# A change to a kernel

A Trainium2 kernel in raw Bass. Each change is traced through the code before it is run; then its result is given, and at the end why.

## The inputs

From the reference program:

~~~python
kernel_name = 'mk_gnn_resnorm_d4_gnn_r8_bb7d9e'
~~~

The reference program's inputs, by name, type and shape:

~~~text
x: float32 [1250, 512]
src: int32 [21250]
dst: int32 [21250]
edge_type_2: int32 [21250]
L0_gnn_W: float32 [512, 512]
L0_gnn_b: float32 [512]
L0_gnn_gamma: float32 [512]
L0_gnn_beta: float32 [512]
L1_gnn_W_self1: float32 [512, 512]
L1_gnn_W_neigh1: float32 [512, 512]
L1_gnn_b1: float32 [512]
L1_gnn_W_self2: float32 [512, 512]
L1_gnn_W_neigh2: float32 [512, 512]
L1_gnn_b2: float32 [512]
L2_gnn_basis1: float32 [30, 512, 512]
L2_gnn_att1: float32 [2, 30]
L2_gnn_gate_w1: float32 [2, 512, 1]
L2_gnn_root1: float32 [512, 512]
L2_gnn_bias1: float32 [512]
L2_gnn_basis2: float32 [30, 512, 512]
L2_gnn_att2: float32 [2, 30]
L2_gnn_gate_w2: float32 [2, 512, 1]
L2_gnn_root2: float32 [512, 512]
L2_gnn_bias2: float32 [512]
L3_gnn_W1: float32 [512, 512]
L3_gnn_b1: float32 [512]
L3_gnn_W2: float32 [512, 512]
L3_gnn_b2: float32 [512]
~~~

## The kernel

This version passes the check below. Parts that the changes do not touch are left out, as marked.

~~~python
import concourse.bass as bass
from concourse import mybir
from contextlib import ExitStack
import numpy as np
N, D, E = 1250, 512, 21250
REL, BASES = 2, 30
P = 128
NT = -(-N // P)
NP = NT * P
LAST = N - (NT - 1) * P
KT = D // P
WIN = 64
NWIN = NP // WIN
CHUNKS = 170
PAD = 4000
OH = 4
LEAST = 3
# ... lines 18 to 28 stand in the diff
]
# ... lines 30 to 40 stand in the diff
    with ctx:
        def sb(name, shape, dt):
            return ctx.enter_context(nc.sbuf_tensor(name, shape, dt))
        def sem(name):
            return ctx.enter_context(nc.semaphore(name))
        A = sb("A", [P, REL, NT, NP], f16)
        AT = sb("AT", [P, NT, NP], f16)
        S = sb("S", [P, NT, D], f32)
        S16 = S[:, :, :].bitcast(f16)
        Zraw = sb("Zraw", [P, REL * 2 * NT * D], f16)
        Z = Zraw[:, :].rearrange("p (r h t d) -> p r h t d", r=REL, h=2, t=NT)
        hT = sb("hT", [P, 2, 2, D], f16)
        W = sb("W", [P, 3, 2, KT, D], f16)
        acc = sb("acc", [P, REL, KT, D], f32)
        stage = sb("stage", [P, KT, D], f32)
        w1 = sb("w1", [P, 2, D], f32)
        w2 = sb("w2", [P, 2, D], f32)
        xr = sb("xr", [P, 2, D], f32)
        bias = sb("bias", [P, D], f32)
# ... lines 60 to 65 stand in the diff
        rdeg = sb("rdeg", [P, NT], f32)
        dinv = sb("dinv", [P, NT], f32)
# ... lines 68 to 74 stand in the diff
        gin = sb("gin", [P, 2], f32)
        gmax = sb("gmax", [P, 2], f32)
# ... lines 77 to 80 left out
        s_in = sb("s_in", [P, NU], f32)
# ... lines 82 to 84 left out
        stt = sb("stt", [P, 2, 6], f32)
        mv = sb("mv", [P, NT, 2], f32)
        mvr = sb("mvr", [P, 2, 2], f32)
# ... lines 88 to 90 left out
        rsl = sb("rsl", [P, NT], f32)
# ... lines 92 to 103 left out
        zview = carver(Zraw[:, :])
# ... lines 105 to 113 left out
        HC = CHUNKS // 2
# ... lines 115 to 121 left out
        rngr = wview(4 * 2 * NWIN).bitcast(f32)
        w_st = zview(4 * NWIN).bitcast(f32)
# ... lines 124 to 131 stand in the diff
            return x_first[:, t, :] if t < 5 else x_next[:, t - 5, :] if t < 9 else xr[:, 1, :]
        T = ctx.enter_context(nc.psum_tensor("T", [P, 2, D], f32))
        Dp = ctx.enter_context(nc.psum_tensor("Dp", [P, 2, 3, D], f32))
        Df = Dp[:, :, :, :].rearrange("p a j d -> p a (j d)")
        LN = [u for u in range(NU) if UNITS[u]["ln"]]
        e_src, e_dst, e_typ, e_row, e_x = (sem(n) for n in ("e_src", "e_dst", "e_typ", "e_row", "e_x"))
# ... lines 138 to 144 stand in the diff
        s_tbl = sem("s_tbl")
        s_oh = sem("s_oh")
# ... lines 147 to 150 left out
        s_ate = sem("s_ate")
        s_xin, s_xmax, s_s0 = sem("s_xin"), sem("s_xmax"), sem("s_s0")
        s_gin = sem("s_gin")
# ... lines 154 to 160 stand in the diff
        s_gw = sem("s_gw")
        s_bn = sem("s_bn")
# ... lines 163 to 166 left out
        s_whi = sem("s_whi")
        s_wlo = sem("s_wlo")
# ... lines 169 to 188 stand in the diff
        s_gt, s_gz = sem("s_gt"), sem("s_gz")
        s_xl = {u: [sem(f"s_xl{u}_{j}") for j in range(2)] for u in LN[1:]}
        s_xst = {u: [sem(f"s_xst{u}_{j}") for j in range(2)] for u in LN}
# ... lines 192 to 197 stand in the diff
        def wait(eng, s, n):
            if not isinstance(n, int) or n > 0:
                eng.wait_ge(s, n)
# ... lines 201 to 203 left out
        def tiles(eng, body, hook=None):
# ... lines 205 to 212 left out
            pair("loop", 3)
            if hook:
                hook("after", 3, 1)
            pair("P4", 4)
# ... lines 217 to 223 stand in the diff
                n = counts.get(place, 0)
                if n:
                    loop = 2 if place == "loop" else 1
                    schedule(phase, place, "basis", (L, b, n), loop)
                    b += n * loop
                weights(phase, place)
            return b
# ... lines 231 to 237 stand in the diff
                return
            mats, u = UNITS[u + 1]["mats"], u + 1
            mx, first, rest = WHERE[u - 1]
            half = (len(mats) + 1) // 2
            for m, name in enumerate(mats):
                if place == mx and name[:3] != "acc":
                    schedule(phase, place + "+", "max", (u, m))
            for m, name in enumerate(mats):
                if place == (first if m < half else rest) and name[:3] != "acc":
# ... lines 247 to 270 stand in the diff
        def window_range(eng, w):
            word = eng.value_load(tbl[0:1, ds(w, 1)], min_val=0, max_val=(NWIN * CHUNKS // 2 << 16) - 1)
            why = "packed so, from values clamped there"
            first = nc.s_assert_within(eng.snap(word & 255), 0, CHUNKS - 2 * LEAST, skip_runtime_bounds_check_because=why)
            pairs = nc.s_assert_within(eng.snap((word >> 8) & 255), LEAST, CHUNKS // 2, skip_runtime_bounds_check_because=why)
            return first, pairs, eng.snap(word >> 16)
        def planned_bases(phase, place, p, j, step):
            for kind, what, g in plan.get((phase, place), []):
                L, b0_, count = what
# ... lines 280 to 286 left out
        def _(sp):
            sp.dma_start(dstr[0:HC, :, :], dst_r).then_inc(e_row, 16)
# ... lines 289 to 299 stand in the diff
                    sp.wait_ge(s_own[u - 1], NT)
# ... lines 301 to 340 stand in the diff
                    sp.dma_start(out[ds(t * P, P), :], w1[:, j, :]).then_inc(s_xst[NU - 1][j], 16)
            tiles(sp, store)
            for j in range(2):
                sp.wait_ge(s_xst[NU - 1][j], 8 * NT)
        @block.gpsimd
        def _(pool):
# ... lines 347 to 353 left out
            pool.iota(code, [[1, REL], [2, WIN]], base=0, channel_multiplier=0, **kw).then_inc(s_const, 1)
            pool.iota(iota_n, [[1, NP]], base=0, channel_multiplier=0, **kw).then_inc(s_const, 1)
            pool.memset(ident[:, :], 0.0).then_inc(s_pch, 1)
            pool.wait_ge(s_pch, 1)
            pool.affine_select(out=ident[:, :], in_=ident[:, :], compare_op=ALU.not_equal, fill=1.0, base=0,
                               pattern=[[-1, P]], channel_multiplier=1).then_inc(s_const, 1)
            pool.wait_ge(s_rng, 1)
# ... lines 361 to 368 stand in the diff
            def low_weights(u, m):
                for h in range(2):
                    n = halves_split(u - 1) + 2 * m + h
                    of_acc = UNITS[u]["mats"][m][:3] == "acc"
# ... lines 373 to 380 left out
            def weight_work(u, place, j):
                mats = UNITS[u + 1]["mats"]
                mx, first, rest = WHERE[u]
                half = (len(mats) + 1) // 2
                if j == 1 and place == mx:
                    reduce_weights(u + 1)
                for m in range(len(mats)):
                    if j == 1 and place == (first if m < half else rest):
                        low_weights(u + 1, m)
            pool.wait_ge(s_xin, 1)
            pool.partition_all_reduce(xmax[:, :], xin[:, :], P, RMAX).then_inc(s_xmax, 1)
# ... lines 392 to 399 stand in the diff
                    pool.wait_ge(ready, t + 1)
                    wait(pool, done, t)
                    pool.tensor_tensor(total[0:rows, :], total[0:rows, :], src[0:rows, :], ALU.add).then_inc(done, 1)
                weight_work(0, {1: "P0", 3: "P1", NT - 1: "after"}.get(t), 1)
# ... lines 404 to 412 left out
        def _(pe):
            def pair_product(ready, slot, j, start, stop):
                pe.wait_ge(s_oh, ready)
                for q in range(2):
                    for c in range(0, NP, D):
                        w = min(D, NP - c)
                        last = nc.tensor.matmul(Df[:, j, c:c + w], oh_dst[:, ds(slot * (2 * P) + q * P, P)],
# ... lines 420 to 422 left out
            def window(w, j):
                _, pairs, base = window_range(pe, w)
                wait(pe, s_wev, w * 2 - 2)
                pair_product(base + 1, pe.snap(base & (OH - 1)), j, True, False)
                with pe.Fori(1, pairs - 1) as i:
                    pair_product(base + i + 1, pe.snap((base + i) & (OH - 1)), j, False, False)
                pair_product(base + pairs, pe.snap((base + pairs + (OH - 1)) & (OH - 1)), j, False, True)
                pe.wait_ge(s_win, w + 1)
# ... lines 431 to 467 stand in the diff
                            last = nc.tensor.matmul(T[:, h, k * P:(k + 1) * P],
                                                    S16[:, ds(t, 1), h * D + k * P:h * D + (k + 1) * P]
                                                    .rearrange("p a c -> p (a c)"), ident[:, :], start=True, stop=True)
                    last.then_inc(s_t, 1)
                def dense(t, j):
# ... lines 473 to 533 left out
        def _(act):
            def window_out(w, j, t):
                act.wait_ge(s_win, w + 1)
                for r in range(REL):
                    nc.scalar.activation(A[WIN * j:WIN * (j + 1), r, ds(t, 1), :],
                                         Dp[WIN * r:WIN * (r + 1), j, :, :].rearrange("p j d -> p (j d)")[:, 0:NP],
                                         ACT.Copy, accum_out=dg[WIN * j:WIN * (j + 1), r, ds(t, 1)]).then_inc(s_wev, 1)
            def turned_out(t, g):
# ... lines 542 to 556 stand in the diff
            def high_weights(u, m, g):
                of_acc = UNITS[u]["mats"][m][:3] == "acc"
# ... lines 559 to 561 left out
                for h in range(2):
# ... lines 563 to 565 left out
                    nc.scalar.activation(source[h], source[h], ACT.Copy, scale=sW[:, u:u + 1]).then_inc(s_wsc, 1)
                for h in range(2):
                    act.wait_ge(s_wsc, n + h + 1)
                    nc.scalar.activation(W[:, m, 0, 2 * h:2 * h + 2, :], source[h], ACT.Copy).then_inc(s_whi, 1)
            def weight_work(u, place, j):
                mats = UNITS[u + 1]["mats"]
                _, first, rest = WHERE[u]
# ... lines 573 to 589 stand in the diff
                split_x(t)
            tile_out(NT - 2)
# ... lines 592 to 599 left out
            for u, unit in enumerate(UNITS):
                nz = unit["nz"]
                def hT_out(t, j, u=u):
                    act.wait_ge(s_t, t + (NT * u + 1))
                    wait(act, s_d, t + (NT * u - 1))
                    nc.scalar.activation(hT[:, j, :, :], T[:, :, :], ACT.Copy).then_inc(s_hT, 1)
                def load_residual(t, j):
                    act.dma_start(xr[:, j, :], xres[ds(t * P, P), :]).then_inc(s_xl[u][j], 16)
# ... lines 608 to 625 stand in the diff
                        load_residual(t + 2, j)
                def z_out(t, j):
# ... lines 628 to 634 left out
                    for r in range(nz):
                        if u == 0:
                            scale = zsc0[:, ds(t, 1)]
                        elif nz == 2:
                            scale = zsc[:, r, ds(t, 1)]
                        else:
                            scale = 2.0 ** -unit["zexp"]
                        nc.scalar.activation(Z[:, r, 0, ds(t, 1), :], Dp[:, j, r:r + 1, :], ACT.Copy,
                                             scale=scale).then_inc(s_zhi[u], 1)
# ... lines 644 to 646 left out
                if nz == 2:
                    hT_out(1, 1)
                    act.wait_ge(s_gl, 3 * NT * (u - 2))
                    nc.scalar.activation(gate[:, :, :], glog[:, :, :], ACT.Sigmoid,
                                         scale=i_in[:, u:u + 1]).then_inc(s_gt, 1)
# ... lines 652 to 662 left out
                def relu_step(t, j):
# ... lines 664 to 674 stand in the diff
                    act.wait_ge(b_c, t + 1)
                    wait(act, b_q, t - 1)
                    nc.scalar.activation(w1[:, j:j + 1, :], S[:, ds(t, 1), :], ACT.Square).then_inc(b_sq, 1)
                    wait(act, s_dout, t)
# ... lines 679 to 691 left out
                else:
# ... lines 693 to 698 left out
                    act.dma_start(xr[0:LAST, 1, :], x[9 * P:N, :]).then_inc(s_xa[1], 16)
                    act.wait_ge(b_vr, 1)
# ... lines 701 to 712 stand in the diff
                        if t == 3:
# ... lines 714 to 717 left out
        def _(dve):
# ... lines 719 to 730 left out
            for g in range(2):
# ... lines 732 to 734 left out
                for q in range(2):
                    part = rng[0:HC, q * NWIN:(q + 1) * NWIN]
                    last = v.scalar_tensor_tensor(part, fl[0:HC, NWIN:2 * NWIN], cid[0:HC, 2 * q + g:2 * q + g + 1],
# ... lines 738 to 742 left out
            dve.wait_ge(e_src, 16)
# ... lines 744 to 749 stand in the diff
            link(v.tensor_tensor(w_n, rngr[:, NWIN:2 * NWIN], w_st, ALU.subtract))
            link(v.tensor_scalar(w_n, w_n, float(2 * LEAST), 1.0, ALU.max, ALU.add))
# ... lines 752 to 764 left out
            def windows(w0, w1_):
                with dve.Fori(w0, w1_) as w:
                    first, pairs, base = window_range(dve, w)
                    with dve.Fori(0, pairs) as i:
# ... lines 769 to 778 left out
                        for q in range(2):
                            last = v.tensor_scalar(oh_src[:, ds(slot * (2 * NP) + q * NP, NP)], iota_n,
# ... lines 781 to 788 left out
            def weights_max(u, gs):
                k = 0
# ... lines 791 to 797 stand in the diff
                        continue
                    for q in range(KT):
                        dve.wait_ge(st_full[q], 16 * (gs[m] + 1))
                        v.tensor_reduce(mcol[:, k:k + 1], stage[:, q, :], AX.X, ALU.max,
                                        apply_absolute_value=True).then_inc(st_free[q], 1)
                        k += 1
                dve.wait_ge(st_free[KT - 1], gs[m] + 1)
                v.tensor_reduce(mw[:, u % 2:u % 2 + 1], mcol[:, 0:k], AX.X, ALU.max).then_inc(s_mw, 1)
            def scales(u):
# ... lines 807 to 819 left out
                if unit["nz"] and not unit["ln"]:
# ... lines 821 to 823 left out
                    else:
                        g = 1 if u == 3 else 0
                        dve.wait_ge(s_gmax, 1)
                        link(v.tensor_scalar(tmpc[:, 2:3], gmax[:, g:g + 1], 1.0, float(D), ALU.add, ALU.mult))
                        link(v.tensor_tensor(tmpc[:, 2:3], tmpc[:, 2:3], mwg[:, u:u + 1], ALU.mult))
                    link(v.tensor_tensor(tmpc[:, 3:4], tmpc[:, 2:3], mb[:, :], ALU.add))
# ... lines 830 to 838 stand in the diff
                        part = acc[:, r, q, :]
                        a = att[:, r, ds(b, 1)]
                        if isinstance(b, int) and b == 0:
                            last = v.tensor_scalar(part, stage[:, q, :], a, None, ALU.mult)
                        else:
                            last = v.scalar_tensor_tensor(part, stage[:, q, :], a, part, ALU.mult, ALU.add)
                    last.then_inc(st_free[q], 1)
            def planned(phase, place, p, j):
                planned_bases(phase, place, p, j, basis_step)
                kind, u = phase
# ... lines 849 to 877 left out
            link(v.tensor_scalar(zsc0[:, :], dinv[:, :], 2.0 ** -UNITS[0]["zexp"], None, ALU.mult))
            assert chain[0] == Z_SCALED, chain[0]
            link(v.tensor_scalar(aggc[:, 0, :], dinv[:, :], ownc[:, 0:1], 2.0 ** UNITS[0]["zexp"], ALU.mult, ALU.mult))
            for u, unit in enumerate(UNITS):
                nz = unit["nz"]
                def z_low(t, j):
                    if u == 0:
                        scale = zsc0[:, ds(t, 1)]
                    elif nz == 2:
                        scale = zsc[:, 0, ds(t, 1)]
                    else:
                        scale = 2.0 ** -unit["zexp"]
# ... lines 890 to 892 left out
                    if nz == 2:
                        dve.wait_ge(s_zhi[u], t * nz + 2)
                        v.scalar_tensor_tensor(Z[:, 1, 1, ds(t, 1), :], Dp[:, j, 1:2, :], zsc[:, 1, ds(t, 1)],
                                               Z[:, 1, 0, ds(t, 1), :], ALU.mult, ALU.subtract).then_inc(s_zlp[u], 1)
                    if unit["own"] is not None:
                        o = unit["own"]
                        v.scalar_tensor_tensor(S[:, ds(t, 1), :], Dp[:, j, o:o + 1, :], ownc[:, u:u + 1],
                                               bias[:, :].rearrange("p (a d) -> p a d", a=1),
                                               ALU.mult, ALU.add).then_inc(s_own[u], 1)
                def low_part(t, j):
# ... lines 903 to 915 stand in the diff
                    v.reciprocal(rs[:, ds(t, 1)], sd[:, ds(t, 1)]).then_inc(s_rs, 1)
                    dve.wait_ge(s_rs, t * 2 + (2 * before + 1))
# ... lines 918 to 926 stand in the diff
                    for r in range(REL):
                        wait(dve, s_gl, t * 3 + (3 * NT * (u - 2) + r))
                        v.tensor_tensor_reduce(out=products, in0=operand[:, j, :], in1=gw[:, r, :], scale=1.0,
                                               scalar=0.0, op0=ALU.mult, op1=ALU.add,
                                               accum_out=glr[:, j, r:r + 1]).then_inc(s_gl, 1)
                    dve.wait_ge(s_gl, t * 3 + (3 * NT * (u - 2) + 2))
                    v.tensor_copy(glog[:, :, ds(t, 1)], glr[:, j, :]).then_inc(s_gl, 1)
# ... lines 934 to 940 stand in the diff
                        if u == 3:
                            if not (isinstance(t, int) and t < 2):
                                dve.wait_ge(s_gl, t * 3 + (3 * NT - 3))
                    c = aggc[:, u, ds(t, 1)] if u in (1, 2) else aggc[:, u, 0:1]
                    v.scalar_tensor_tensor(w1[:, j:j + 1, :], Dp[:, j, 2:3, :], c, S[:, ds(t, 1), :],
                                           ALU.mult, ALU.add).then_inc(s_pre[u], 1)
                    first = isinstance(t, int) and t == 0
# ... lines 948 to 957 left out
                    if not first:
                        low_part(t - 1, 1 - j)
                def join_residual(t, j, op):
# ... lines 961 to 967 stand in the diff
                                           ALU.mult, ALU.add).then_inc(s_own[u], 1)
# ... lines 969 to 976 stand in the diff
                def normalize_last(t, j):
                    tile_moved(dve, s_xst[u], t - 2, j)
                    normalize(t, j, 1.0, w2[:, j:j + 1, :])
                def conv_step(t, j):
                    dve.wait_ge(s_agg[0], t + 1)
                    v.scalar_tensor_tensor(S[:, ds(t, 1), :], Dp[:, j, 2:3, :], aggc[:, 0, ds(t, 1)],
                                           b0b.rearrange("p (a d) -> p a d", a=1), ALU.mult, ALU.add).then_inc(b_h, 1)
# ... lines 984 to 997 left out
                    v.tensor_scalar(zsc[:, :, :], gate[:, :, :], 2.0 ** -unit["zexp"], None, ALU.mult).then_inc(s_gz, 1)
# ... lines 999 to 1003 left out
                tiles(dve, z_low, lambda place, p, j: planned(("dense", u), place, p, j))
# ... lines 1005 to 1010 left out
                tiles(dve, conv_step if u == 0 else after_agg, lambda place, p, j: planned(("agg", u), place, p, j))
# ... lines 1012 to 1027 left out
                def shift_tile(t):
                    dve.wait_ge(b_n1, t + 1)
                    v.tensor_tensor(w1[:, t % 2, :], w1[:, t % 2, :], mean, ALU.add).then_inc(b_n2, 1)
                def join_tile(t):
# ... lines 1032 to 1042 stand in the diff
                    join_tile(t - 1)
                join_tile(NT - 1)
                dve.wait_ge(s_sd0, 1)
                link(v.reciprocal(rs[:, :], sd[:, :]))
                link(v.tensor_scalar(rsl[:, :], rs[:, :], LN_SCALE, None, ALU.mult))
# ... lines 1048 to 1056 stand in the diff
_OUTS = [((N, D), "float32")]
def kernel(**inputs):
# ... lines 1059 to 1068 left out
    lay = {
# ... lines 1070 to 1072 left out
        "Ws2": g["L1_gnn_W_self2"], "Wn2": g["L1_gnn_W_neigh2"], "b2": g["L1_gnn_b2"],
    }
# ... lines 1075 to 1080 stand in the diff
    for name, a in lay.items():
        a = np.ascontiguousarray(a)
        arrays[f"in_{name}"] = a
        args[name] = nc.dram_tensor(f"in_{name}", a.shape, _mybir.dt.from_np(a.dtype), kind="ExternalInput").ap()
# ... lines 1085 to 1090 stand in the diff
~~~

## The check

Each version is built for the chip and then run in the instruction-level simulator with its race detector on. The run must end, and the outputs must be finite and agree with the reference within bounds. A version can fail by a data race, a semaphore race, a deadlock, NaN or inf, wrong values, a read of memory that it has not written, or a refusal by the build. The simulator fills memory that was never written with NaN and refuses most reads of bytes that still belong to an earlier tile.

## Change 1, to the kernel above

~~~diff
--- before.py
+++ after.py
@@ -18,11 +18,15 @@
 EPS = 1e-5
 LN_SCALE = 512.0
 TOP = 2.0 ** 14
+PAIRS = BASES // 2
+GROUPS = 2 * KT
+MIX_SLOTS = 8
+MIX_AT = {w: (PAIRS // 2 if w % 2 == 0 else PAIRS - PAIRS // 2) for w in range(2 * GROUPS)}
 UNITS = [
     dict(mats=["W0"], nz=1, own=None, zexp=24, bias=None, ln=True),
     dict(mats=["Wn1", "Ws1"], nz=1, own=1, zexp=18, bias="b1", ln=False),
     dict(mats=["Wn2", "Ws2"], nz=1, own=1, zexp=24, bias="b2", ln=True),
-    dict(mats=["acc0", "acc1", "root1"], nz=2, own=2, zexp=18, bias="rb1", ln=False),
+    dict(mats=["mix0", "mix1", "root1"], nz=2, own=2, zexp=18, bias="rb1", ln=False),
     dict(mats=["acc0", "acc1", "root2"], nz=2, own=2, zexp=24, bias="rb2", ln=True),
     dict(mats=["V1"], nz=1, own=0, zexp=18, bias="vb1", ln=False),
     dict(mats=["V2"], nz=0, own=0, zexp=0, bias="vb2", ln=True),
@@ -30,11 +34,12 @@
 def resnorm_gnn_kernel(nc, x, src_t, dst_t, typ_t, dst_r, W0, b0, gamma, beta,
                        Ws1, Wn1, b1, Ws2, Wn2, b2,
                        basis1, att1, gate1, root1, rb1, basis2, att2, gate2, root2, rb2,
-                       V1, vb1, V2, vb2, out, xres):
+                       V1, vb1, V2, vb2, out, xres, mixd):
     f32, f16, i32, u16 = mybir.dt.float32, mybir.dt.float16, mybir.dt.int32, mybir.dt.uint16
     ALU, ACT, AX = mybir.AluOpType, mybir.ActivationFunctionType, mybir.AxisListType
     RMAX = bass.bass_isa.ReduceOp.max
     dram = dict(W0=W0, Wn1=Wn1, Ws1=Ws1, Wn2=Wn2, Ws2=Ws2, root1=root1, root2=root2, V1=V1, V2=V2,
+                mix0=mixd[0], mix1=mixd[1],
                 b1=b1, b2=b2, rb1=rb1, rb2=rb2, vb1=vb1, vb2=vb2)
     NU = len(UNITS)
     ctx = ExitStack()
@@ -60,6 +65,7 @@
         gw = sb("gw", [P, REL, D], f32)
         ident = sb("ident", [P, P], f16)
         att = sb("att", [P, REL, BASES], f32)
+        sd_att = sb("sd_att", [P, BASES], f32)
         dg = sb("dg", [P, REL, NT], f32)
         dout = sb("dout", [P, NT], f32)
         deg = sb("deg", [P, NT], f32)
@@ -68,7 +74,7 @@
         zsc0 = sb("zsc0", [P, NT], f32)
         zsc = sb("zsc", [P, REL, NT], f32)
         aggc = sb("aggc", [P, NU, NT], f32)
-        mcol = sb("mcol", [P, 2 * KT], f32)
+        mcol = sb("mcol", [P, 3 * KT], f32)
         mw = sb("mw", [P, 2], f32)
         mwg = sb("mwg", [P, NU], f32)
         mb = sb("mb", [P, 1], f32)
@@ -124,8 +130,13 @@
         w_n = zview(4 * NWIN).bitcast(i32)
         w_p = zview(4 * NWIN).bitcast(f32)
         w_c = [zview(4 * NWIN).bitcast(f32) for _ in range(2)]
-        b0b, gamb, betb, mean, bnsc, csum, csq, shift = (zview(4 * D).bitcast(f32) for _ in range(8))
+        b0b, gamb, betb, mean, bnsc, csum, csq, shift = bn = [zview(4 * D).bitcast(f32) for _ in range(8)]
         onesn = zview(4 * P).bitcast(f32)
+        mixT = W[:, 2, :, :, :].rearrange("p h k d -> p (h k d)").bitcast(f32)[:, 0:BASES * P // 2]
+        mix_in = bn
+        mix_out = gw
+        attp = sd_att[:, :]
+        eye = hT[:, 1, 1, D - P // 2:D]
         x_first = Zraw[:, 0:5 * 2 * D].bitcast(f32).rearrange("p (t d) -> p t d", t=5)
         x_next = W[:, 2, :, :, :].rearrange("p h k d -> p (h k d)").bitcast(f32).rearrange("p (t d) -> p t d", t=4)
         def x_again(t):
@@ -138,7 +149,6 @@
         s_pad = sem("s_pad")
         s_const = sem("s_const")
         s_chain = sem("s_chain")
-        s_carry_dve = sem("s_carry_dve")
         s_pch = sem("s_pch")
         s_rng = sem("s_rng")
         s_rngr = sem("s_rngr")
@@ -154,7 +164,13 @@
         s_gmax = sem("s_gmax")
         s_dsq = sem("s_dsq")
         s_dout = sem("s_dout")
-        s_att = [sem("s_att0"), sem("s_att1")]
+        s_att = sem("s_att")
+        e_att = sem("e_att")
+        s_eye, s_mixT = sem("s_eye"), sem("s_mixT")
+        mx_full = [sem(f"mx_full{i}") for i in range(MIX_SLOTS)]
+        s_mx = sem("s_mx")
+        s_mxe = sem("s_mxe")
+        s_mxst = sem("s_mxst")
         st_full = [sem(f"st_full{q}") for q in range(KT)]
         st_free = [sem(f"st_free{q}") for q in range(KT)]
         s_bias = sem("s_bias")
@@ -169,20 +185,20 @@
         s_t = sem("s_t")
         s_hT = sem("s_hT")
         s_d = sem("s_d")
-        s_ready = {u: sem(f"s_ready{u}") for u in range(NU)}
+        s_ready = sem("s_ready")
         s_zhi = {u: sem(f"s_zhi{u}") for u in range(6)}
         s_zlo = {u: sem(f"s_zlo{u}") for u in range(6)}
         s_zlp = {u: sem(f"s_zlp{u}") for u in (3, 4)}
         s_own = {u: sem(f"s_own{u}") for u in range(1, 7)}
         s_agg = {u: sem(f"s_agg{u}") for u in range(6)}
         s_pre = {u: sem(f"s_pre{u}") for u in range(1, 6)}
-        s_v = {u: sem(f"s_v{u}") for u in LN}
+        s_v = sem("s_v")
         s_bs = sem("s_bs")
-        s_mv = {u: sem(f"s_mv{u}") for u in LN}
+        s_mv = sem("s_mv")
         s_sd0 = sem("s_sd0")
         s_sd = sem("s_sd")
         s_rs = sem("s_rs")
-        s_r = {u: sem(f"s_r{u}") for u in range(NU)}
+        s_r = sem("s_r")
         s_hi = {u: sem(f"s_hi{u}") for u in range(6)}
         s_xs = {u: sem(f"s_xs{u}") for u in LN[:3]}
         s_gl = sem("s_gl")
@@ -192,6 +208,7 @@
         s_xa = [sem(f"s_xa{j}") for j in range(2)]
         b_h, b_sum, b_mean, b_shift, b_c, b_sq, b_q, b_var, b_sd, b_vr = (
             sem("b_" + n) for n in ("h", "sum", "mean", "shift", "c", "sq", "q", "var", "sd", "vr"))
+        b_zero = sem("b_zero")
         b_n1, b_n2, b_g = sem("b_n1"), sem("b_n2"), sem("b_g")
         x_sc, x_hi = sem("x_sc"), sem("x_hi")
         ds = bass.ds
@@ -217,7 +234,7 @@
         plan, events = {}, []
         def schedule(phase, place, kind, what, loop=1):
             g = sum(e[3] for e in events)
-            events.append((kind, what, loop, loop * (what[2] if kind == "basis" else 1), g))
+            events.append((kind, what, phase, loop * (what[2] if kind == "basis" else 1), g))
             plan.setdefault((phase, place), []).append((kind, what, g))
         def bases(phase, counts, b, L):
             for place in ("P0", "P1", "loop", "after", "P4"):
@@ -231,7 +248,6 @@
         def plain_mats(u):
             return [m for m in UNITS[u]["mats"] if m[:3] != "acc"]
         WHERE = {u: ("P0", "P1", "after") for u in range(6)}
-        WHERE[3] = ("after", "after", "after")
         def weights(phase, place):
             kind, u = phase
             if kind != "agg":
@@ -247,24 +263,19 @@
                     schedule(phase, place + "+", "split", (u, m))
         schedule(("dense", -1), "", "max", (0, 0))
         schedule(("dense", -1), "", "split", (0, 0))
-        b = bases(("dense", 0), dict(P1=1, P4=2), 0, 0)
-        b = bases(("agg", 0), dict(loop=1), b, 0)
-        b = bases(("dense", 1), dict(P0=2, P1=2, loop=2, P4=3), b, 0)
-        b = bases(("agg", 1), dict(P0=1, loop=1), b, 0)
-        b = bases(("dense", 2), dict(P0=2, P1=2, loop=2, P4=3), b, 0)
+        bases(("dense", 0), {}, 0, 1)
+        b = bases(("agg", 0), dict(loop=1), 0, 1)
+        b = bases(("dense", 1), dict(P0=1, P1=1, loop=2, P4=1), b, 1)
+        b = bases(("agg", 1), dict(P0=1, P1=1, loop=1, P4=1), b, 1)
+        b = bases(("dense", 2), dict(P0=1, P1=1, loop=2, P4=1), b, 1)
+        b = bases(("agg", 2), {}, b, 1)
+        b = bases(("dense", 3), dict(P0=2, P1=2, loop=2, P4=1), b, 1)
         assert b == BASES, b
-        b = 0
-        bases(("agg", 2), {}, 0, 1)
-        b = bases(("dense", 3), dict(P0=3, P1=3, loop=3, P4=4), b, 1)
-        b = bases(("agg", 3), dict(P0=5, P1=5, loop=2), b, 1)
-        assert b == BASES, b
+        bases(("agg", 3), {}, 0, 1)
         for u in (4, 5):
             bases(("dense", u), {}, 0, 0)
             bases(("agg", u), {}, 0, 0)
-        BASIS_END = {}
-        for kind, what, loop, n, g in events:
-            if kind == "basis":
-                BASIS_END[3 if what[0] == 0 else 4] = g + n
+        BASIS_END = max(g + n for kind, what, phase, n, g in events if kind == "basis")
         Z_SCALED = 37
         def halves_split(u):
             return sum(2 * len(v["mats"]) for v in UNITS[:u + 1])
@@ -289,11 +300,16 @@
             sp.dma_start(dst_i, dst_t).then_inc(e_dst, 16)
             sp.dma_start(typ_i, typ_t).then_inc(e_typ, 16)
             sp.dma_start(src_i, src_t).then_inc(e_src, 16)
+            for b2 in range(2):
+                sp.dma_start(attp[b2 * 64:(b2 + 1) * 64, :], att1[b2:b2 + 1, :].broadcast_to([64, BASES])).then_inc(e_att, 16)
             sp.wait_ge(s_pad, 1)
             sp.dma_start(S[:, 0:NT - 1, :], x[0:(NT - 1) * P, :].rearrange("(t p) d -> p t d", p=P)).then_inc(e_x, 16)
             sp.dma_start(S[0:LAST, NT - 1, :], x[(NT - 1) * P:N, :]).then_inc(e_x, 16)
-            for tile, vec in ((b0b, b0), (gamb, gamma), (betb, beta)):
-                sp.dma_start(tile, vec.rearrange("(a d) -> a d", a=1).broadcast_to([P, D])).then_inc(s_bn, 16)
+            def load_mix(g):
+                for b in range(PAIRS):
+                    n = g * PAIRS + b
+                    wait(sp, s_mx, n - MIX_SLOTS + 1)
+                    sp.dma_start(mix_in[n % MIX_SLOTS], basis1[g, b, :, :]).then_inc(mx_full[n % MIX_SLOTS], 16)
             seen = set()
             def load_bias(u):
                 if u >= 2:
@@ -301,40 +317,50 @@
                 sp.dma_start(bias[:, :], dram[UNITS[u]["bias"]].rearrange("(a d) -> a d", a=1)
                              .broadcast_to([P, D])).then_inc(s_bias, 16)
                 if u == 3:
+                    sp.wait_ge(s_mxst, 16 * REL * GROUPS)
                     load_gates(gate1)
             def load_gates(g):
                 for r in range(REL):
                     sp.dma_start(gw[:, r, :], g[r:r + 1, :, 0].broadcast_to([P, D])).then_inc(s_gw, 16)
-            def load_att(L):
+            def load_att():
                 sp.dma_start(att[:, :, :].rearrange("p r b -> p (r b)"),
-                             (att1, att2)[L].rearrange("(a r) b -> a (r b)", a=1)
-                             .broadcast_to([P, REL * BASES])).then_inc(s_att[L], 16)
-            for kind, what, loop, n, g in events:
+                             att2.rearrange("(a r) b -> a (r b)", a=1)
+                             .broadcast_to([P, REL * BASES])).then_inc(s_att, 16)
+            gates2_at = next(e[1] for e in events if e[0] == "basis" and e[2] == ("dense", 3))
+            for kind, what, phase, n, g in events:
                 if kind == "basis":
                     L, b0_, count = what
                     if b0_ == 0:
-                        load_att(L)
+                        load_att()
+                    if what is gates2_at:
+                        sp.wait_ge(s_gl, 3 * NT)
+                        load_gates(gate2)
                     def basis_loads(i):
                         for q in range(KT):
                             wait(sp, st_free[q], i + g)
-                            sp.dma_start(stage[:, q:q + 1, :], (basis1, basis2)[L]
-                                         [ds(i + b0_, 1), q * P:(q + 1) * P, :]
+                            sp.dma_start(stage[:, q:q + 1, :], basis2[ds(i + b0_, 1), q * P:(q + 1) * P, :]
                                          .rearrange("a p d -> p a d")).then_inc(st_full[q], 16)
                     for i in range(n):
                         basis_loads(i)
-                    if L and b0_ == 0:
-                        sp.wait_ge(s_gl, 3 * NT)
-                        load_gates(gate2)
                 else:
                     u, m = what
+                    if kind == "split" and u == 0:
+                        for mix_group in range(4):
+                            load_mix(mix_group)
                     if kind == "max" and u not in seen and UNITS[u]["bias"]:
                         load_bias(u)
                         seen.add(u)
                     for q in range(KT):
                         wait(sp, st_free[q], g)
                         sp.dma_start(stage[:, q, :], dram[UNITS[u]["mats"][m]][q * P:(q + 1) * P, :]).then_inc(st_full[q], 16)
+                    if kind == "split" and u == 0:
+                        for mix_group in range(4, GROUPS):
+                            load_mix(mix_group)
+                        sp.wait_ge(s_mx, PAIRS * GROUPS)
+                        for tile, vec in ((b0b, b0), (gamb, gamma), (betb, beta)):
+                            sp.dma_start(tile, vec.rearrange("(a d) -> a d", a=1).broadcast_to([P, D])).then_inc(s_bn, 16)
             def store(t, j):
-                sp.wait_ge(s_r[NU - 1], t + 1)
+                sp.wait_ge(s_r, NT * (NU - 1) + t + 1)
                 if isinstance(t, int) and t == NT - 1:
                     sp.dma_start(out[t * P:N, :], w1[0:LAST, j, :]).then_inc(s_xst[NU - 1][j], 16)
                 else:
@@ -361,8 +387,6 @@
             pool.partition_all_reduce(rngr, rng, P, RMAX).then_inc(s_rngr, 1)
             pool.memset(epsc[:, :], EPS).then_inc(s_const, 1)
             pool.memset(onesn, 1.0 / N).then_inc(s_const, 1)
-            pool.memset(csum, 0.0).then_inc(s_const, 1)
-            pool.memset(csq, 0.0).then_inc(s_const, 1)
             def reduce_weights(u):
                 pool.wait_ge(s_mw, u + 1)
                 pool.partition_all_reduce(mwg[:, u:u + 1], mw[:, u % 2:u % 2 + 1], P, RMAX).then_inc(s_mwr, 1)
@@ -392,8 +416,12 @@
             reduce_weights(0)
             for t in range(NT):
                 pool.wait_ge(x_hi, t + 1)
-                pool.tensor_tensor(S16[:, t, D:2 * D], w1[:, t % 2, :], S16[:, t, 0:D], ALU.subtract).then_inc(s_ready[0], 1)
+                pool.tensor_tensor(S16[:, t, D:2 * D], w1[:, t % 2, :], S16[:, t, 0:D], ALU.subtract).then_inc(s_ready, 1)
             low_weights(0, 0)
+            pool.wait_ge(s_mx, PAIRS * GROUPS)
+            pool.memset(csum, 0.0).then_inc(b_zero, 1)
+            pool.memset(csq, 0.0).then_inc(b_zero, 1)
+            pool.wait_ge(b_zero, 2)
             for t in range(NT):
                 rows = P if t < NT - 1 else LAST
                 for src, total, ready, done in ((S[:, t, :], csum, b_c, b_sum), (w1[:, t % 2, :], csq, b_sq, b_q)):
@@ -431,37 +459,49 @@
                 pe.sem_inc(s_ohu, 1)
             def turn_counts(t, g):
                 pe.wait_ge(s_wev, t * 4 + 4)
-                wait(pe, s_ate, t * 3 + (g - (1, 3, 2)[g] + 1))
+                wait(pe, s_ate, t * 3 + g)
                 for q, m in enumerate(range(4 * g, min(4 * g + 4, NT))):
                     for r in range(REL):
-                        last = nc.tensor.matmul(T[:, g % 2, q * P:(q + 1) * P],
+                        last = nc.tensor.matmul(T[:, 0, q * P:(q + 1) * P],
                                                 A[:, r, ds(t, 1), m * P:(m + 1) * P].rearrange("p a c -> p (a c)"),
                                                 ident[:, :], start=(r == 0), stop=(r == REL - 1))
                 last.then_inc(s_at, 1)
             pe.sem_inc(s_ohu, OH)
             pe.wait_ge(s_const, 9)
             pe.wait_ge(s_tbl, 1)
-            window(0, 0)
-            window(1, 1)
-            for t in range(1, 2):
+            pe.wait_ge(s_mixT, 1)
+            mixed = [0]
+            def mix(count):
+                for n in range(mixed[0], mixed[0] + count):
+                    g, b = n // PAIRS, n % PAIRS
+                    if b == 0 and g:
+                        pe.wait_ge(s_mxe, g)
+                    pe.wait_ge(mx_full[n % MIX_SLOTS], 16 * (n // MIX_SLOTS + 1))
+                    nc.tensor.matmul(T[:, 1, :], mixT[:, b * P:(b + 1) * P], mix_in[n % MIX_SLOTS],
+                                     start=(b == 0), stop=(b == PAIRS - 1)).then_inc(s_mx, 1)
+                mixed[0] += count
+            for t in range(NT):
+                half = MIX_AT.get(2 * t, 0)
                 window(2 * t, 0)
-                turn_counts(t - 1, 0)
-                turn_counts(t - 1, 1)
+                if t:
+                    turn_counts(t - 1, 0)
+                    mix(half // 2)
+                    turn_counts(t - 1, 1)
+                    mix(half - half // 2)
+                else:
+                    mix(half)
                 window(2 * t + 1, 1)
-                turn_counts(t - 1, 2)
-            with pe.Fori(2, NT) as t:
-                window(t * 2, 0)
-                turn_counts(t - 1, 0)
-                turn_counts(t - 1, 1)
-                window(t * 2 + 1, 1)
-                turn_counts(t - 1, 2)
+                if t:
+                    turn_counts(t - 1, 2)
+                mix(MIX_AT.get(2 * t + 1, 0))
+            assert mixed[0] == PAIRS * GROUPS
             for g in range(3):
                 turn_counts(NT - 1, g)
             pe.wait_ge(s_ate, 3 * NT)
             for u, unit in enumerate(UNITS):
                 nm, nz = len(unit["mats"]), unit["nz"]
                 def turn(t, j, u=u):
-                    pe.wait_ge(s_ready[u], t + 1)
+                    pe.wait_ge(s_ready, NT * u + t + 1)
                     wait(pe, s_hT, t + NT * u)
                     for h in range(2):
                         for k in range(KT):
@@ -542,15 +582,27 @@
                 act.wait_ge(s_at, t * 3 + (g + 1))
                 n = min(4, NT - 4 * g)
                 nc.scalar.activation(AT[:, 4 * g:4 * g + n, ds(t * P, P)],
-                                     T[:, g % 2, 0:n * P].rearrange("p (m c) -> p m c", m=n), ACT.Copy).then_inc(s_ate, 1)
+                                     T[:, 0, 0:n * P].rearrange("p (m c) -> p m c", m=n), ACT.Copy).then_inc(s_ate, 1)
+            def mixed_out(g):
+                act.wait_ge(s_mx, PAIRS * (g + 1))
+                wait(act, s_mxst, 16 * REL * (g - 1))
+                nc.scalar.activation(mix_out[:, g % 2, :], T[:, 1, :], ACT.Copy).then_inc(s_mxe, 1)
+                act.wait_ge(s_mxe, g + 1)
+                for r in range(REL):
+                    act.dma_start(mixd[r, g * 64:(g + 1) * 64, :],
+                                  mix_out[r * 64:(r + 1) * 64, g % 2, :]).then_inc(s_mxst, 16)
             def tile_out(t):
                 window_out(t * 2, 0, t)
-                turned_out(t - 1, 0)
-                turned_out(t - 1, 1)
+                if t:
+                    turned_out(t - 1, 0)
+                    turned_out(t - 1, 1)
                 window_out(t * 2 + 1, 1, t)
-                turned_out(t - 1, 2)
+                if t:
+                    turned_out(t - 1, 2)
+                if t < GROUPS:
+                    mixed_out(t)
             def split_x(t):
-                wait(act, s_ready[0], t - 1)
+                wait(act, s_ready, t - 1)
                 nc.scalar.activation(w1[:, t % 2, :], S[:, t, :], ACT.Copy, scale=s_in[:, 0:1]).then_inc(x_sc, 1)
                 act.wait_ge(x_sc, t + 1)
                 nc.scalar.activation(S16[:, t, 0:D], w1[:, t % 2, :], ACT.Copy).then_inc(x_hi, 1)
@@ -573,17 +625,14 @@
                 half = (len(mats) + 1) // 2
                 for m in range(len(mats)):
                     if m < half:
-                        planned_at, done_at = first, ("P4", 0) if u == 3 else (first, 1)
+                        planned_at, done_at = first, (first, 1)
                     else:
-                        planned_at, done_at = rest, ("P4", 1 if u == 3 else 0)
+                        planned_at, done_at = rest, ("P4", 0)
                     if (place, j) == done_at:
                         at_g = {what[1]: g for kind, what, g in plan.get((("agg", u), planned_at + "+"), [])
                                 if kind == "split"}
                         high_weights(u + 1, m, at_g.get(m))
-            window_out(0, 0, 0)
-            window_out(1, 1, 0)
-            tile_out(1)
-            with act.Fori(2, NT - 2) as t:
+            for t in range(NT - 2):
                 tile_out(t)
             act.wait_ge(s_s0, 1)
             for t in range(0, 5):
@@ -608,18 +657,18 @@
                 def ln_step(t, j):
                     if isinstance(t, int) and t == NT - 2:
                         hT_out(0, 0, u + 1)
-                    act.wait_ge(s_mv[u], t + 1)
+                    act.wait_ge(s_mv, NT * LN.index(u) + t + 1)
                     nc.scalar.activation(sd[:, ds(t, 1)], mvr[:, j, 1:2], ACT.Sqrt,
                                          bias=epsc[:, 0:1]).then_inc(s_sd, 1)
                     if not (isinstance(t, int) and t >= NT - 2):
                         load_residual(t + 2, j)
-                    act.wait_ge(s_r[u], t + 1)
+                    act.wait_ge(s_r, NT * u + t + 1)
                     nc.scalar.activation(S16[:, ds(t, 1), 0:D], w1[:, j:j + 1, :], ACT.Copy).then_inc(s_hi[u], 1)
                     nc.scalar.activation(w2[:, j, :], w1[:, j, :], ACT.Copy, scale=1.0 / LN_SCALE).then_inc(s_xs[u], 1)
                     act.wait_ge(s_xs[u], t + 1)
                     act.dma_start(xres[ds(t * P, P), :], w2[:, j, :]).then_inc(s_xst[u][j], 16)
                 def last_deviation(t, j):
-                    act.wait_ge(s_mv[u], t + 1)
+                    act.wait_ge(s_mv, NT * LN.index(u) + t + 1)
                     nc.scalar.activation(sd[:, ds(t, 1)], mvr[:, j, 1:2], ACT.Sqrt,
                                          bias=epsc[:, 0:1]).then_inc(s_sd, 1)
                     if not (isinstance(t, int) and t >= NT - 2):
@@ -664,11 +713,11 @@
                     if isinstance(t, int) and t == NT - 2:
                         hT_out(0, 0, u + 1)
                     act.wait_ge(s_pre[u], t + 1)
-                    wait(act, s_ready[u + 1], t - 1)
+                    wait(act, s_ready, NT * (u + 1) + t - 1)
                     if u == 3:
                         if not (isinstance(t, int) and t < 2):
                             act.wait_ge(s_gl, t * 3 + (3 * NT - 3))
-                    nc.scalar.activation(w2[:, j, :], w1[:, j, :], ACT.Relu, scale=s_in[:, u + 1:u + 2]).then_inc(s_r[u], 1)
+                    nc.scalar.activation(w2[:, j, :], w1[:, j, :], ACT.Relu, scale=s_in[:, u + 1:u + 2]).then_inc(s_r, 1)
                     nc.scalar.activation(S16[:, ds(t, 1), 0:D], w1[:, j:j + 1, :], ACT.Relu,
                                          scale=s_in[:, u + 1:u + 2]).then_inc(s_hi[u], 1)
                 def square_step(t, j):
@@ -701,12 +750,12 @@
                     nc.scalar.activation(csq, bnsc, ACT.Sqrt).then_inc(b_sd, 1)
                     for t in range(NT):
                         act.wait_ge(b_n2, t + 1)
-                        wait(act, s_v[0], t - 1)
+                        wait(act, s_v, t - 1)
                         nc.scalar.activation(w2[:, t % 2, :], w1[:, t % 2, :], ACT.Gelu).then_inc(b_g, 1)
-                    act.wait_ge(s_mv[0], NT)
+                    act.wait_ge(s_mv, NT)
                     nc.scalar.activation(sd[:, :], mv[:, :, 1], ACT.Sqrt, bias=epsc[:, 0:1]).then_inc(s_sd0, 1)
                     for t in range(NT):
-                        act.wait_ge(s_r[0], t + 1)
+                        act.wait_ge(s_r, t + 1)
                         nc.scalar.activation(S16[:, t, 0:D], w1[:, t % 2, :], ACT.Copy).then_inc(s_hi[0], 1)
                         act.wait_ge(s_xs[0], t + 1)
                         act.dma_start(xres[t * P:(t + 1) * P, :], x_again(t)).then_inc(s_xst[0][t % 2], 16)
@@ -744,6 +793,14 @@
             v.tensor_copy(src_f, src_i)
             link(v.tensor_copy(key_f, typ_i))
             link(v.scalar_tensor_tensor(key_f, dst_i, 2.0, key_f, ALU.mult, ALU.add))
+            dve.wait_ge(e_att, 32)
+            dve.wait_ge(s_const, 9)
+            v.tensor_tensor(eye, ident[:, 0:P // 2], ident[:, P // 2:P], ALU.add).then_inc(s_eye, 1)
+            dve.wait_ge(s_eye, 1)
+            v.tensor_tensor(mixT.rearrange("p (a i) -> p a i", a=BASES),
+                            eye.rearrange("p (a i) -> p a i", a=1).broadcast_to([P, BASES, P // 2]),
+                            attp.rearrange("p (a i) -> p a i", i=1).broadcast_to([P, BASES, P // 2]),
+                            ALU.mult).then_inc(s_mixT, 1)
             dve.wait_ge(s_rngr, 1)
             link(v.tensor_scalar(w_st, rngr[:, 0:NWIN], -1.0, 256.0, ALU.mult, ALU.add))
             link(v.tensor_scalar(w_st, w_st, float(CHUNKS - 2 * LEAST), None, ALU.min))
@@ -791,7 +848,7 @@
                 for m, name in enumerate(UNITS[u]["mats"]):
                     if name[:3] == "acc":
                         for q in range(KT):
-                            dve.wait_ge(st_free[q], BASIS_END[u])
+                            dve.wait_ge(st_free[q], BASIS_END)
                         v.tensor_reduce(mcol[:, k:k + 1], acc[:, m, :, :].rearrange("p q d -> p (q d)"), AX.X, ALU.max,
                                         apply_absolute_value=True)
                         k += 1
@@ -830,9 +887,7 @@
                     power_scale(s_in[:, u + 1:u + 2], i_in[:, u + 1:u + 2], tmpc[:, 3:4])
             def basis_step(phase, L, b, g, h):
                 if isinstance(b, int) and b == 0:
-                    dve.wait_ge(s_att[L], 16)
-                    if L:
-                        dve.wait_ge(s_wlo, halves_split(2) + 4)
+                    dve.wait_ge(s_att, 16)
                 for q in (2 * h, 2 * h + 1):
                     dve.wait_ge(st_full[q], (g + 1) * 16)
                     for r in range(REL):
@@ -903,13 +958,12 @@
                     r = w1 if unit["ln"] else w2
                     dve.wait_ge(s_hi[u], t + 1)
                     v.tensor_tensor(S16[:, ds(t, 1), D:2 * D], r[:, j:j + 1, :], S16[:, ds(t, 1), 0:D],
-                                    ALU.subtract).then_inc(s_ready[u + 1], 1)
+                                    ALU.subtract).then_inc(s_ready, 1)
                 def stats(t, j):
-                    dve.wait_ge(s_v[u], t + 1)
+                    dve.wait_ge(s_v, NT * LN.index(u) + t + 1)
                     v.bn_stats(stt[:, j, :], w2[:, j, :]).then_inc(s_bs, 1)
                     dve.wait_ge(s_bs, t + (LN.index(u) * NT + 1))
-                    dve.sem_inc(s_carry_dve, 1)
-                    v.bn_aggr(mvr[:, j, :], stt[:, j, :]).then_inc(s_mv[u], 1)
+                    v.bn_aggr(mvr[:, j, :], stt[:, j, :]).then_inc(s_mv, 1)
                 def normalize(t, j, scale, source):
                     before = (LN.index(u) - 1) * NT
                     dve.wait_ge(s_sd, t + (before + 1))
@@ -918,9 +972,9 @@
                     v.tensor_scalar(rsl[:, ds(t, 1)], rs[:, ds(t, 1)], scale, None, ALU.mult).then_inc(s_rs, 1)
                     dve.wait_ge(s_rs, t * 2 + (2 * before + 2))
                     v.tensor_scalar(w1[:, j:j + 1, :], source, mvr[:, j, 0:1],
-                                    rsl[:, ds(t, 1)], ALU.subtract, ALU.mult).then_inc(s_r[u], 1)
+                                    rsl[:, ds(t, 1)], ALU.subtract, ALU.mult).then_inc(s_r, 1)
                 def gates(t, j, operand):
-                    dve.wait_ge(s_r[u], t + 1)
+                    dve.wait_ge(s_r, NT * u + t + 1)
                     if u == 3:
                         dve.wait_ge(s_hi[u], t + 1)
                     products = Z[:, 1, 0, 0, :] if u == 2 else w1[:, j, :]
@@ -934,7 +988,7 @@
                 def after_agg(t, j):
                     dve.wait_ge(s_agg[u], t + 1)
                     if unit["ln"]:
-                        wait(dve, s_ready[u + 1], t - 1)
+                        wait(dve, s_ready, NT * (u + 1) + t - 1)
                         wait(dve, s_xs[u], t - 1)
                     else:
                         wait(dve, s_hi[u], t - 1)
@@ -961,7 +1015,7 @@
                     dve.wait_ge(s_pre[u], t + 1)
                     tile_moved(dve, s_xl[u], t, j)
                     tile_moved(dve, s_xst[u], t - 2, j)
-                    v.scalar_tensor_tensor(w2[:, j, :], w1[:, j, :], 0.0, xr[:, j, :], op, ALU.add).then_inc(s_v[u], 1)
+                    v.scalar_tensor_tensor(w2[:, j, :], w1[:, j, :], 0.0, xr[:, j, :], op, ALU.add).then_inc(s_v, 1)
                 def last_tile(t, j):
                     dve.wait_ge(s_d, t + (NT * u + 1))
                     v.scalar_tensor_tensor(acc[:, 0, j, :], Dp[:, j, 0, :], ownc[:, u:u + 1], bias[:, :],
@@ -969,8 +1023,8 @@
                     dve.wait_ge(s_own[u], t + 1)
                     tile_moved(dve, s_xl[u], t, j)
                     if isinstance(t, int) and t < 2:
-                        dve.wait_ge(s_ready[u], NT - 1 + t)
-                    v.tensor_tensor(w2[:, j, :], acc[:, 0, j, :], xr[:, j, :], ALU.add).then_inc(s_v[u], 1)
+                        dve.wait_ge(s_ready, NT * u + NT - 1 + t)
+                    v.tensor_tensor(w2[:, j, :], acc[:, 0, j, :], xr[:, j, :], ALU.add).then_inc(s_v, 1)
                     stats(t, j)
                     if not (isinstance(t, int) and t == 0):
                         normalize_last(t - 1, 1 - j)
@@ -1032,11 +1086,11 @@
                     dve.wait_ge(b_g, t + 1)
                     dve.wait_ge(s_xa[0 if t < 5 else 1], 16 if t < 5 else 32)
                     v.scalar_tensor_tensor(S[:, t, :], x_again(t), 2.0, w2[:, t % 2, :],
-                                           ALU.mult, ALU.add).then_inc(s_v[0], 1)
-                    dve.wait_ge(s_v[0], t + 1)
+                                           ALU.mult, ALU.add).then_inc(s_v, 1)
+                    dve.wait_ge(s_v, t + 1)
                     v.bn_stats(stt[:, t % 2, :], S[:, t, :]).then_inc(s_bs, 1)
                     dve.wait_ge(s_bs, t + 1)
-                    v.bn_aggr(mv[:, t, :], stt[:, t % 2, :]).then_inc(s_mv[0], 1)
+                    v.bn_aggr(mv[:, t, :], stt[:, t % 2, :]).then_inc(s_mv, 1)
                 shift_tile(0)
                 for t in range(1, NT):
                     shift_tile(t)
@@ -1048,9 +1102,9 @@
                 for t in range(NT):
                     v.tensor_scalar(x_again(t), S[:, t, :], mv[:, t, 0:1], rs[:, t:t + 1],
                                     ALU.subtract, ALU.mult).then_inc(s_xs[0], 1)
-                    wait(dve, s_ready[1], t - 1)
+                    wait(dve, s_ready, NT + t - 1)
                     v.tensor_scalar(w1[:, t % 2, :], S[:, t, :], mv[:, t, 0:1], rsl[:, t:t + 1],
-                                    ALU.subtract, ALU.mult).then_inc(s_r[0], 1)
+                                    ALU.subtract, ALU.mult).then_inc(s_r, 1)
                     if t:
                         low_part(t - 1, (t - 1) % 2)
                 low_part(NT - 1, 1)
@@ -1075,6 +1129,8 @@
     for n in ("1", "2"):
         for a, b in (("basis", "basis"), ("att", "att"), ("gate", "gate_w"), ("root", "root"), ("rb", "bias")):
             lay[a + n] = g[f"L2_gnn_{b}{n}"]
+    lay["basis1"] = lay["basis1"].reshape(PAIRS, 2, GROUPS, 64, D).transpose(2, 0, 1, 3, 4).reshape(GROUPS, PAIRS, P, D)
+    lay["att1"] = lay["att1"].reshape(REL, PAIRS, 2).transpose(2, 1, 0).reshape(2, BASES)
     lay.update({"V1": g["L3_gnn_W1"], "vb1": g["L3_gnn_b1"], "V2": g["L3_gnn_W2"], "vb2": g["L3_gnn_b2"]})
     nc = _bacc.Bacc("TRN2", target_bir_lowering=False, num_devices=1)
     arrays, args = {}, {}
@@ -1085,6 +1141,7 @@
     for i, (shape, dtype) in enumerate(_OUTS):
         args["out"] = nc.dram_tensor(f"out_{i}", shape, _mybir.dt.from_np(np.dtype(dtype)), kind="ExternalOutput").ap()
     args["xres"] = nc.dram_tensor("xres", (NP, D), _mybir.dt.float32, kind="Internal").ap()
+    args["mixd"] = nc.dram_tensor("mixd", (REL, D, D), _mybir.dt.float32, kind="Internal").ap()
     resnorm_gnn_kernel(nc, **args)
     r = _run(nc, [arrays], core_ids=[0])
     return r.results[0]["out_0"]
~~~

### Trace

1. Inventory, in diff order.
 - Constants PAIRS=15, GROUPS=8, MIX_SLOTS=8, MIX_AT; unit 3 uses mix0/mix1 from a new DRAM tensor `mixd`.
 - New `sd_att` (120 B); `mcol` 8→12 columns (16 B).
 - Aliases: `mixT` on W[:,2], `mix_in` on the eight `bn` tiles, `mix_out` on `gw`, `eye` on hT.
 - Semaphores: `s_ready`, `s_v`, `s_mv`, `s_r` merged; `s_att` single; `e_att`, `s_eye`, `s_mixT`, `mx_full[8]`, `s_mx`, `s_mxe`, `s_mxst`, `b_zero` added; `s_carry_dve` removed.
 - Plan: only basis2 goes through `acc`; WHERE[3] becomes the default; BASIS_END is one number.
 - SP: loads attp, mix inputs, late b0/gamma/beta, gate2 at dense 3.
 - Pool: csum/csq memsets move behind `s_mx`.
 - PE: transposed counts all use T bank 0, mix uses T bank 1, loop unrolled.
 - ACT: `mixed_out` and stores. DVE: eye/mixT and renumbered waits. Host: basis1 and att1 re-laid.

2. Plan arithmetic. Bases: agg0 2; dense1 1+1+4+1=7 (9); agg1 1+1+2+1=5 (14); dense2 7 (21); dense3 2+2+4+1=9 (30). The assert holds. Base 0 now falls in "loop": is `b` still an int there, so that `acc` is initialised? `pair("loop", 3)` is called with a literal pair number, so the loop is unrolled; the index formula itself is left out. `mcol` needs 3*4=12 columns for unit 3, and has 12.

3. Mix algebra. att1 becomes [2, pair*2+r]; partition b2*64+i holds att of parity b2. `eye` is 1 at column p mod 64. mixT column pair*128+r*64+i is therefore eye times att[r, 2*pair+b2]. basis1 becomes [g][pair][b2*64+i][d], so the product at row r*64+i is the wanted sum, and the stores put it at `mixd[r, g*64:...]`. 1920 fp32 columns fit in W[:,2]'s 2048. Output 512 fp32 is one bank. Both operands are fp32. The values are right.

4. Mix input ring. Load n waits `s_mx` ≥ n-7: n=8 waits 1, n=60 waits 53, n=119 waits 112. The slot semaphore waits 16*(n//8+1); each slot has its own semaphore and its next load follows the matmul that read it. Closed. b0/gamma/beta and csum/csq reuse these bytes after `s_mx` ≥ 120, so their writes follow all reads.

5. PE against ACT. MIX_AT gives 7+8=15 per tile for windows 0..15, 120 in all. Group g's first matmul waits `s_mxe` ≥ g, after ACT has copied bank 1. For bank 0, `t * 3 + g` waits every earlier turned copy: t=0,g=0 skips, t=4,g=1 waits 13, t=9,g=2 waits 29. Does dense 0 overwrite bank 1 before group 7 is copied? `s_ate` ≥ 30 comes from ACT instructions behind `mixed_out(7)` in a strict FIFO. Closed.

6. SP order. Groups 4 to 7 are behind the split load of W0, which waits `st_free` ≥ 1 from the DVE maximum of W0. If DVE took that maximum after all windows, PE would starve at t=4. The place of that call is left out, so no verdict rests on it.

7. `s_const`: two increments go while `pe.wait_ge(s_const, 9)` stays and DVE gains the same wait. Remaining printed increments are code, iota_n, ident, epsc and onesn, five; four more would have to be in the omitted Pool lines. The two removed ones were the last in order, so a 9 that did not count them is consistent, but the deciding lines are left out.

8. Merged semaphores. `s_ready`: Pool gives 10 for unit 0, `low_part` 10 for each of units 1..6. PE waits 10u+t+1; last_tile t=1 waits 60+9+1=70, the exact total. `s_r` has ten per unit, alternately DVE and ACT; a unit's first increment depends on the preceding unit's full use. `s_v` and `s_mv` use LN index 0..3 with ten each; unit 2 starts at 11. At t=0 `NT*(u+1)-1` is already met. Closed.

9. `mixd` and `gw`. SP waits `s_mxst` ≥ 256 = 16*2*8 before gate1 overwrites `gw` and before mix0 is read back. That is every store, so a full total. Gate2 waits `s_gl` ≥ 30, after all unit 2 reads. Closed.

10. `mix_out` reuse inside ACT. The lines are `wait(act, s_mxst, 16 * REL * (g - 1))`, the copy into `mix_out[:, g % 2, :]`, then two stores, each `.then_inc(s_mxst, 16)`.
 g=0: no wait, two stores from slot 0. g=1: wait 0, skipped; two stores from slot 1. g=2: wait 32, then slot 0 is overwritten.
 Is anything requiring group 0 to finish before group 1's stores are issued? Between them ACT waits on `s_mx`, `s_wev`-side work and `s_mxe`; none of these depends on `s_mxst`. So four stores can be in flight on one semaphore, and 32 can be met by increments of group 1 while part of group 0 is unread. At g=7 the wait is 192 with group 6's stores likewise outstanding beside group 5's.

11. Does queue order rescue it? All stores issue from ACT. The Trainium skill's DMA page says the SDMA engines finish independently, that completion is not FIFO per issuing engine, and that two in-flight DMAs sharing a semaphore let a wait pass early; it asks for one semaphore per in-flight slot. The kernel's other rings follow that form: `s_xst{u}_{j}`, `s_xl{u}_{j}`, `mx_full{i}`. Here two slots share one, so the wait does not identify group g-2's stores. The suspicion stands; the consequent overwrite of `mix_out` is a second effect of it.

12. Weighing. Arithmetic, PSUM banks and merged counts hold. Steps 6 and 7 depend on omitted lines and stay open. The printed fault is the shared `s_mxst`, first met at g=2; with ordinary timing the data may still come out right, so the failure rests on the detector objecting to the ambiguous wait. The forecast is a semaphore race there.

Verdict before the run: it fails with a semaphore race (chance of passing: 36 in 100).

### Result

The version failed with a semaphore race.

~~~text
SemaphoreRace: Activation (I-10139) waits for semaphore $139 s_mxst >= 32, which can be met by Activation (I-10106) (incremented it to 16), Activation (I-10107) (incremented it to 32) and also by Activation (I-10123) (incremented it to 48), Activation (I-10124) (incremented it to 64): on hardware the wait may pass after either.
~~~

## Trying a fix

Steps 10 and 11 found this. `s_mxst` >= 32 was meant for group 0's stores (I-10106, I-10107), but group 1's (I-10123, I-10124) add to the same count. A repair can count each half of `mix_out` separately, as `s_xst` does.

~~~diff
--- before.py
+++ after.py
@@ -171,5 +171,5 @@
         s_mx = sem("s_mx")
         s_mxe = sem("s_mxe")
-        s_mxst = sem("s_mxst")
+        s_mxst = [sem(f"s_mxst{j}") for j in range(2)]
         st_full = [sem(f"st_full{q}") for q in range(KT)]
         st_free = [sem(f"st_free{q}") for q in range(KT)]
@@ -318,5 +318,6 @@
                              .broadcast_to([P, D])).then_inc(s_bias, 16)
                 if u == 3:
-                    sp.wait_ge(s_mxst, 16 * REL * GROUPS)
+                    for j in range(2):
+                        sp.wait_ge(s_mxst[j], 16 * REL * (GROUPS // 2))
                     load_gates(gate1)
             def load_gates(g):
@@ -586,10 +587,10 @@
             def mixed_out(g):
                 act.wait_ge(s_mx, PAIRS * (g + 1))
-                wait(act, s_mxst, 16 * REL * (g - 1))
+                wait(act, s_mxst[g % 2], 16 * REL * (g // 2))
                 nc.scalar.activation(mix_out[:, g % 2, :], T[:, 1, :], ACT.Copy).then_inc(s_mxe, 1)
                 act.wait_ge(s_mxe, g + 1)
                 for r in range(REL):
                     act.dma_start(mixd[r, g * 64:(g + 1) * 64, :],
-                                  mix_out[r * 64:(r + 1) * 64, g % 2, :]).then_inc(s_mxst, 16)
+                                  mix_out[r * 64:(r + 1) * 64, g % 2, :]).then_inc(s_mxst[g % 2], 16)
             def tile_out(t):
                 window_out(t * 2, 0, t)
~~~

Group g waits for 32 * (g // 2) on its half's semaphore, the full total so far; that half's next stores are issued after the wait. SP waits for 128 on each, all sixteen stores. One semaphore more still leaves fewer than before change 1, by four. The risk is a second fault later than group 2: the place of the W0 maximum, the merged counts and the views in left-out lines. The printed parts of these look sound. Chance of passing: 73 in 100.

The patched version passed the check.

The run confirms that the patched version ends with neither race nor wrong values in the simulator; it was not run on a chip. The patch cures the fault: each half of `mix_out` has its own count, and group g still waits only for the stores of group g-2. It gives up no part of the change, and one more semaphore is its cost. The three hunks were tested together only.

## Why change 1 failed

The deciding rule comes from the Trainium skill's DMA page: SDMA engines finish independently, so two DMAs in flight on one semaphore can let a wait pass early. By that page a chip could be harmed too, with slot 0 overwritten during the store, so wrong weights could reach `mixd` (not run). Before the change these lines needed no protection, since `mixed_out` and its stores did not exist.

The trace in hindsight. The forecast was right. Step 10 decided it and step 11 gave the rule.

One side phrase in step 10 is false: ACT waits on "`s_wev`-side work". ACT increments `s_wev`; the printed waits in `window_out` and `turned_out` are `s_win` and `s_at`. The finding is unaffected.

Step 2's "so the loop is unrolled" rested on left-out lines, as did steps 6 and 7, which said so. The repair touches none of these, so the pass of the patched version settles in the simulator that SP, PE and DVE do not starve and that the 9 on `s_const` is reachable. It settles nothing about a chip.

To carry over. When several DMAs add to one semaphore, check each wait on it for increments that it does not count. Such an increment is safe if it is ordered after the wait, or after the increments that the wait counts. If it is ordered after neither, as with the other slot's stores here, the wait can pass before the DMAs it was meant for have finished.
